# A change to a kernel

A Trainium2 kernel in raw Bass. Each change is traced through the code before it is run; then its result is given, and at the end why.

## The inputs

From the reference program:

~~~python
kernel_name = 'mk_decoder_postln_d2_seqx_r4_1a5188'
~~~

The reference program's inputs, by name, type and shape:

~~~text
x: float32 [8, 256, 256]
ctx_1024: float32 [8, 256, 256]
fside_BxSxS2_0: float32 [8, 256, 256]
mask_Bx1xSxS2_ik1: int32 [8, 1, 256, 256]
mask_Bx1xSxS2_bk0: bool [8, 1, 256, 256]
L0_attn_Wz: float32 [4, 256, 64]
L0_attn_bz: float32 [4, 64]
L0_attn_Wh: float32 [4, 256, 64]
L0_attn_bh: float32 [4, 64]
L0_attn_Wg: float32 [256, 256]
L0_attn_bg: float32 [256]
L0_xattn_Wq: float32 [256, 256]
L0_xattn_bq: float32 [256]
L0_xattn_Wk: float32 [256, 256]
L0_xattn_bk: float32 [256]
L0_xattn_Wv: float32 [256, 256]
L0_xattn_bv: float32 [256]
L0_xattn_Wo: float32 [256, 256]
L0_xattn_bo: float32 [256]
L0_ffn_weight: float32 [256, 256]
L0_ffn_gamma: float32 [256]
L0_ffn_beta: float32 [256]
L1_attn_Wq: float32 [256, 256]
L1_attn_bq: float32 [256]
L1_attn_Wk: float32 [256, 256]
L1_attn_bk: float32 [256]
L1_attn_Wv: float32 [256, 256]
L1_attn_bv: float32 [256]
L1_attn_Wo: float32 [256, 256]
L1_attn_bo: float32 [256]
L1_attn_rel_k: float32 [41, 16]
L1_attn_rel_v: float32 [41, 16]
L1_xattn_Wk: float32 [256, 256]
L1_xattn_bk: float32 [256]
L1_xattn_Wq: float32 [256, 256]
L1_xattn_bq: float32 [256]
L1_xattn_Wv: float32 [256, 256]
L1_xattn_bv: float32 [256]
L1_xattn_Wo: float32 [256, 256]
L1_xattn_bo: float32 [256]
L1_ffn_w_gate: int32 [768, 256]
L1_ffn_w_up: int32 [768, 256]
L1_ffn_w_down: int32 [256, 768]
~~~

## The kernel

This version passes the check below. Parts that the changes do not touch are left out, as marked.

~~~python
from contextlib import ExitStack
import concourse.bass as bass
import numpy as np
from concourse import mybir
F32 = mybir.dt.float32
BF16 = mybir.dt.bfloat16
F32R = mybir.dt.float32r
I32 = mybir.dt.int32
U8 = mybir.dt.uint8
ALU = mybir.AluOpType
ACT = mybir.ActivationFunctionType
AX = mybir.AxisListType
RMAX = bass.bass_isa.ReduceOp.max
RADD = bass.bass_isa.ReduceOp.add
P = 128
B, S, D = 8, 256, 256
H, DH = 16, 16
HID = 768
FT = D // P
# ... lines 20 to 26 left out
INV_SCALE = 0.25
VW = 32
NB = 2 * REL
RW = P + REL - 1
EW = P + RW
NPART = 15
NBAND = NPART + NB - 1
# ... lines 34 to 43 left out
def ge(eng, sem, value):
    if isinstance(value, int) and value <= 0:
        return
    eng.wait_ge(sem, value)
# ... lines 48 to 52 left out
class Steps:
    def __init__(self, eng, sem, batch, per):
        self.eng, self.sem, self.start, self.per, self.n = eng, sem, batch * per, per, 0
# ... lines 56 to 64 left out
def decoder_kernel(nc, xT, ctxT, fside, mask0, mask1, wmats, cols_d, rows_d, gb, gate_up, down,
                   ident_d, rel_k_d, rel_v_d, mix_d, consts_d, out):
    ctx = ExitStack()
    with ctx:
# ... lines 69 to 72 left out
        bank = [ctx.enter_context(nc.psum_tensor(f"bank{i}", [P, 512], F32)) for i in range(8)]
        x_feat = sb("x_feat", [P, FT, B * S])
        x_tok = sb("x_tok", [P, B, TT, D])
        c_feat_at = nc.sbuf_base
        c_feat = sb("c_feat", [P, FT, B * S])
# ... lines 78 to 95 left out
        W = {n: w_all_mats[:, i, :, :] for i, n in enumerate(WMATS)}
# ... lines 97 to 102 left out
        q_full = sb("q_full", [P, FT, S])
# ... lines 104 to 110 left out
        aT = sb("aT", [P, FT, S])
# ... lines 112 to 134 left out
        def batch(t, b):
            return t[:, :, bass.ds(b * S, S)]
        def norm_begin(dve, sem_steps, b, y_ready, y_ready_at, y, with_residual, res_scale=None,
                       parts=(0, 1, 2)):
            step = Steps(dve, sem_steps, b, 4 if with_residual else 3)
            yv = y[:, :].rearrange("p (t f) -> p t f", t=TT)
            src = y_sb if with_residual else yv
# ... lines 142 to 188 left out
        def project_rows(pe, dst, src, w, done):
            for t in range(TT):
                for k in range(FT):
                    last = pe.matmul(dst[:, t * D:(t + 1) * D], src[:, k, t * P:(t + 1) * P],
                                     w[:, k, :], start=(k == 0), stop=(k == FT - 1))
            last.then_inc(done, 1)
# ... lines 195 to 222 left out
        qb = sb("qb", [P, FT])
# ... lines 224 to 230 left out
        g_half, g_evac, g_kept = sem("gru_half"), sem("gru_evac"), sem("gru_kept")
# ... lines 232 to 289 left out
        def take_part(act, b):
            act.wait_ge(g_tanh, b + 1)
            ge(act, g_hb, b)
            act.activation(zz, th[:, :, :], ACT.Identity, bias=hbias[:, 4:5], scale=0.5).then_inc(g_zz, 1)
        def keep_part(act, b):
            ge(act, g_h, b)
            act.activation(za, th[:, :, :], ACT.Identity, bias=hbias[:, 4:5], scale=-0.5).then_inc(g_za, 1)
# ... lines 297 to 303 left out
        def copy_xn(act, t, src):
            hold(act, gx_mm, t + 1)
            act.activation(batch(x_feat, t), src[:, :].rearrange("p (f t) -> p f t", f=FT), ACT.Copy)\
                .then_inc(g_evac, 1)
# ... lines 308 to 357 left out
        def gru_norm_end(dve, t):
            norm_end(dve, g_rstd, t, g_xn, [(gx_mm, t), (g_kept, t)], y_rows)
        x0_prep, x0_bv_wide = sem("x0_prep"), sem("x0_bv_wide")
        def x0_constants(dve):
            qc = cols[:, COLS.index("x0_bq0"):COLS.index("x0_bq0") + 2]
            dve.tensor_scalar(qb[:, 0:2], qc, INV_SCALE, None, ALU.mult).then_inc(x0_prep, 1)
# ... lines 364 to 407 left out
        def first_loads(sp):
            sp.dma_start(x_feat[:, :, 0:S], xT[:, 0:S].rearrange("(k p) n -> p k n", p=P)).then_inc(loaded_x0, 16)
# ... lines 410 to 413 left out
            for k in range(FT):
                sp.dma_start(x_feat[:, k, 2 * S:], xT[k * P:(k + 1) * P, 2 * S:]).then_inc(loaded_x, 16)
            for i, n in enumerate(WMATS[3:]):
                sp.dma_start(W[n][:, :, :], wmats[i + 3].rearrange("(k p) n -> p k n", p=P)).then_inc(loaded_w, 16)
            for k in range(FT):
                sp.dma_start(c_feat[:, k, :], ctxT[k * P:(k + 1) * P, :]).then_inc(loaded_c, 16)
# ... lines 420 to 438 left out
        f_stat, f_rstd, f_steps, f_normed, f_peaks, f_last = (
            sem(f"fold_{n}") for n in ("stat", "rstd", "steps", "normed", "peaks", "last"))
# ... lines 441 to 456 left out
        def context_part(pe, i, m, k):
            if m == 0 and k == 0:
                ge(pe, kv_sb, i - 1)
            part = pe.matmul(context_bank(i)[:, m * S:(m + 1) * S], W["x1_Wk"][:, k, m * P:(m + 1) * P],
                             batch(c_feat, i - B)[:, k, :], start=(k == 0), stop=(k == FT - 1))
            if m == FT - 1 and k == FT - 1:
                part.then_inc(kv_mm, 1)
        def keep_context(act, i):
# ... lines 465 to 471 left out
            else:
                for m in range(FT):
                    last = act.activation(batch(c_feat, i - B)[:, m, :], context_bank(i)[:, m * S:(m + 1) * S],
                                          ACT.Identity, bias=col(f"x1_bk{m}"), scale=1.0)
            last.then_inc(kv_sb, 1)
        def keep_late(dve, i):
            dve.wait_ge(kv_mm, i + 1)
            for m in range(FT):
                last = dve.tensor_scalar(batch(c_feat, i - B)[:, m, :], context_bank(i)[:, m * S:(m + 1) * S],
# ... lines 481 to 485 left out
        x1_q_mm, x1_q_sb, x1_q_split, x1_bv_wide, x1_bias_mm, x1_bias_sb, x1_prep, x1_mask_in, x1_bias_made = (
            sem(f"x1_{n}") for n in ("q_mm", "q_sb", "q_split", "bv_wide", "bias_mm", "bias_sb", "prep", "mask_in",
# ... lines 488 to 490 left out
        def x1_project_q(pe, b, to):
            project_cols(pe, to, W["x1_Wq"], batch(x_feat, b), x1_q_mm)
        def x1_copy_q(act, b, src):
            act.wait_ge(x1_q_mm, b + 1)
            ge(act, x1_q_split, FT * b)
            for m in range(FT):
                last = act.activation(q_full[:, m, :], src[:, m * S:(m + 1) * S],
                                      ACT.Identity, bias=qb[:, m:m + 1], scale=INV_SCALE)
            last.then_inc(x1_q_sb, 1)
        def x1_split_half(pool, b, e):
            pool.tensor_scalar(q_par[:, b % 2, e, :, :], q_full[:, :, :], col(f"pair{e}"), None,
                               ALU.mult).then_inc(x1_q_split, 1)
        def x1_mask_bias(pool, b):
            pool.wait_ge(x1_mask_in, 16 * (b + 1))
            pool.tensor_scalar(x1_bias_two[:, b % 2, :, :], mask_b[:, :, :], 0.0,
                               -1e10 * INV_SCALE, ALU.is_equal, ALU.mult).then_inc(x1_bias_made, 1)
# ... lines 507 to 511 left out
        def attention_bias():
            name = "x0"
            wq, wk, wv, wo = (W[f"{name}_W{c}"] for c in "qkvo")
            s_ = lambda n: sem(f"{name}_{n}")
            q_mm, k_mm, v_mm, s_mm, t_mm, pv_mm, back_mm, at_mm, y_mm = (
                s_(n + "_mm") for n in ("q", "k", "v", "s", "t", "pv", "back", "at", "y"))
            q_sb, k_sb, v_sb, at_sb, ot_sb = (
                s_(n + "_sb") for n in ("q", "k", "v", "at", "ot"))
            q_split, bias_mm, bias_sb, biased = (s_(n) for n in ("q_split", "bias_mm", "bias_sb", "biased"))
            prep, bv_wide = x0_prep, x0_bv_wide
            pt_dve, pt_act = s_("pt_even_sb"), s_("pt_odd_sb")
# ... lines 523 to 528 stand in the diff
            HP = H // FT
            s_bank, t_bank, o_bank, m_bank = bank[0:4], bank[4:6], bank[6], bank[7]
            PTq = q_heads
            OTq = w_all_mats[:, 0:2, :, :].rearrange("p i k n -> p (i k) n")
            rows_of = [Sx[:, :, :, :].rearrange("p a t k -> p (a t) k"),
                       Pr[:, :, :, :].rearrange("p a t k -> p (a t) k")]
            CELL = 4 * FT * S
            q_cells = [exact_cells(f"x0_q_cells{i}", [P, 2, FT, S], q_par_at + 2 * i * CELL) for i in range(2)]
            q_low = exact_cells("x0_q_low", [P, FT, S], q_tok_at)
            k_cells = [[exact_cells(f"x0_k_even{i}", [P, 2, FT, S], rw_at + 2 * i * CELL) for i in range(2)],
# ... lines 539 to 541 left out
            k_high_made, k_low_made, q_moved, q_turned, k_moved, k_turned = (
                s_(n) for n in ("k_high_made", "k_low_made", "q_moved", "q_turned", "k_moved", "k_turned"))
# ... lines 544 to 547 left out
            with nc.Block(no_gpsimd_drain=True) as block:
                @block.tensor
                def _(pe):
                    def scores(n):
                        b, j = divmod(n, NQ)
                        if n == 0:
                            pe.wait_ge(k_sb, 1)
                        ge(pe, s_max, TT * 4 * n)
                        if b == 0:
                            pe.wait_ge(q_split, j % 2 + 1)
                        elif j == 0:
# ... lines 559 to 573 left out
                    def turn(n, g):
                        pe.wait_ge(p_exp, 4 * n + g + 1)
                        if g < 2:
                            ge(pe, pt_act, 2 * (n - 1) + g + 1)
                        else:
                            pe.wait_ge(pt_dve, 2 * n + g - 1)
                        for t in range(TT):
                            for k in range(TT):
                                last = pe.transpose(t_bank[g % 2][:, k * S + t * P:k * S + (t + 1) * P],
                                                    rows_of(g, t)[:, k * P:(k + 1) * P], ident[:, :])
                        last.then_inc(t_mm, 1)
                    def weigh(n):
                        b, j = divmod(n, NQ)
                        pe.wait_ge(pt_dve, 2 * (n + 1))
                        pe.wait_ge(pt_act, 2 * (n + 1))
                        pe.wait_ge(v_sb, b + 1)
                        if n == 0:
                            pe.wait_ge(g_evac, B)
                        ge(pe, ot_sb, n)
                        for k in range(TT):
                            for g in range(4):
                                last = pe.matmul(o_bank[VW * g:VW * (g + 1), 0:S],
                                                 v_two[:, b % 2, k, head(j, g), :],
                                                 PTq[:, 4 * (n % 2) + g, k, :],
                                                 start=(k == 0), stop=(k == TT - 1))
                        last.then_inc(pv_mm, 1)
                    def project_q(b):
                        project_cols(pe, m_bank, wq, batch(x_feat, b), q_mm)
                    def project_k(b):
                        project_cols(pe, m_bank if b else s_bank[3], wk, batch(c_feat, b), k_mm)
                    def project_v(b):
                        project_rows(pe, m_bank, batch(c_feat, b), wv, v_mm)
                    def turn_back(t, tt):
                        for j in range(NQ):
# ... lines 608 to 636 stand in the diff
                        turn(n, 1)
                        if b < B - 2:
                            if b == 0:
# ... lines 640 to 648 stand in the diff
                            else:
# ... lines 650 to 674 stand in the diff
                            scores(n + 1)
                        turn(n, 0)
# ... lines 677 to 687 stand in the diff
                    pe.wait_ge(loaded_c, 16 * FT)
                    pe.wait_ge(g_evac, 1)
                    project_q(0)
                    turn_xn(pe, B - 3, xT_bank)
                    project_k(0)
                    turn_y(pe, B - 2)
                    gate_product(pe, B - 1)
                    pe.wait_ge(bv_wide, 1)
                    for m in range(FT):
                        pe.matmul(t_bank[1][:, 0:D], aT[:, m, 0:P], wo[:, m, :], start=(m == 0), stop=False)
                    pe.matmul(t_bank[1][:, 0:D], ones[:, :], row(f"{name}_bo"), start=False, stop=True)\
                        .then_inc(bias_mm, 1)
                    pe.wait_ge(q_sb, 1)
                    pe.wait_ge(g_evac, 2)
                    project_q(1)
                    turn_xn(pe, B - 2, xT_bank)
                    pe.wait_ge(g_gate, B)
                    scores(0)
                    turn_y(pe, B - 1)
                    pe.wait_ge(g_evac, B - 1)
                    for b in range(B):
                        first_round(b, NQ * b)
                        second_round(b, NQ * b + 1)
                        third_round(b, NQ * b + 2)
                        fourth_round(b, NQ * b + 3)
                    weigh(NQ * B - 1)
# ... lines 714 to 717 left out
                    pe.wait_ge(y_steps, 4 * (B - 2) + 1)
# ... lines 719 to 727 left out
                    pe.wait_ge(at_sb, B)
                    project_rows(pe, m_bank, aT, wo, y_mm)
# ... lines 730 to 738 left out
                def _(act):
                    def exps(n, g):
                        for t in range(TT):
                            act.wait_ge(s_max, TT * (4 * n + g) + t + 1)
                            last = act.activation(rows_of(g, t), rows_of(g, t), ACT.Exp,
                                                  bias=mq[:, g, t:t + 1], scale=-1.0)
# ... lines 745 to 751 left out
                    def copy_ot(n):
                        b, j = divmod(n, NQ)
                        act.wait_ge(pv_mm, n + 1)
                        ge(act, back_mm, TT * b)
                        act.activation(OTq[:, j, :], o_bank[:, 0:S], ACT.Copy).then_inc(ot_sb, 1)
                    def copy_q(b):
                        act.wait_ge(q_mm, b + 1)
                        ge(act, q_split, FT * b)
                        for m in range(FT):
# ... lines 761 to 766 stand in the diff
                        for m in range(FT):
                            last = act.activation(k_whole[:, m, :], m_bank[:, m * S:(m + 1) * S],
                                                  ACT.Identity, bias=col(f"{name}_bk{m}"), scale=1.0)
                        last.then_inc(k_sb, 1)
                    def turn_at(b):
                        act.wait_ge(at_mm, b + 1)
                        ge(act, y_mm, b)
                        act.activation(aT[:, :, :], m_bank[:, :].rearrange("p (f t) -> p f t", f=FT),
                                       ACT.Copy).then_inc(at_sb, 1)
# ... lines 776 to 779 left out
                    copy_q(0)
                    copy_xn(act, B - 3, xT_bank)
                    gate_tanh(act, B - 1)
                    act.wait_ge(bias_mm, 1)
                    act.activation(bias_rep[:, :], t_bank[1][:, 0:D], ACT.Copy).then_inc(bias_sb, 1)
                    copy_xn(act, B - 2, xT_bank)
                    copy_q(1)
                    for b in range(B):
                        for j in range(NQ):
                            n = NQ * b + j
                            if n >= 1:
# ... lines 791 to 797 stand in the diff
                            if n >= 1:
                                turned(n - 1, 3)
                            exps(n, 2)
                            exps(n, 3)
                            if n == 0:
                                copy_xn(act, B - 1, o_bank)
                            if n >= 2:
                                copy_ot(n - 2)
                            if j == 1 and b < B - 2:
                                copy_k(b + 2)
                            if j == 2 and b >= 1:
                                turn_at(b - 1)
                    turned(NQ * B - 1, 2)
                    turned(NQ * B - 1, 3)
                    copy_ot(NQ * B - 2)
                    copy_ot(NQ * B - 1)
                    for i in range(3):
                        keep_context(act, i)
                    turn_at(B - 1)
                    for i in range(3, KV_EARLY):
                        keep_context(act, i)
                @block.vector
                def _(dve):
                    def peaks(n, g):
                        b, j = divmod(n, NQ)
                        if j == 0 and g == 0:
                            dve.wait_ge(bias_made, b + 1)
                        if g == 0:
                            dve.wait_ge(s_mm, n + 1)
                        ge(dve, t_mm, 4 * (n - 1) + g + 1)
                        for t in range(TT):
                            dve.tensor_tensor_reduce(
                                out=rows_of(g, t), in0=s_bank[g][:, t * S:(t + 1) * S],
                                in1=bias_two[:, b % 2, t, :], scale=-1.0, scalar=3e38, op0=ALU.add,
                                op1=ALU.min, accum_out=mq[:, g, t:t + 1]).then_inc(s_max, 1)
# ... lines 833 to 838 left out
                    def copy_first_k():
                        dve.wait_ge(k_mm, 1)
# ... lines 841 to 843 left out
                        last.then_inc(k_sb, 1)
                    def copy_v(b):
                        dve.wait_ge(v_mm, b + 1)
                        ge(dve, pv_mm, NQ * (b - 1))
                        dve.tensor_copy(v_two[:, b % 2, :, :, 0:DH],
                                        m_bank[:, :].rearrange("p (t h d) -> p t h d", t=TT, h=H))\
                            .then_inc(v_sb, 1)
                    def normalise(t, tt):
# ... lines 852 to 923 left out
                    def ternary_sum():
                        dve.wait_ge(t_mm, 4 * NQ * B)
                        dve.wait_ge(q_split, FT * B)
# ... lines 927 to 933 left out
                    def ternary_mask():
                        dve.wait_ge(w_mm, 1)
                        w_step(dve.tensor_scalar(sc[:, 0:1], t_bank[0][:, 0:1], 1.0 / (D * D), 0.7,
# ... lines 937 to 962 left out
                    gru_norm_end(dve, B - 3)
                    gated_output(dve, B - 2)
                    scan(dve, B - 1)
                    gru_norm_begin(dve, B - 2)
                    dve.wait_ge(g_h, B)
                    copy_first_k()
                    gru_norm_end(dve, B - 2)
                    gated_output(dve, B - 1)
                    for b in range(B):
                        for j in range(NQ):
                            n = NQ * b + j
                            peaks(n, 0)
# ... lines 975 to 1002 stand in the diff
                    dve.wait_ge(skew_zeroed, 16 * 2 * TT)
                    dve.wait_ge(band_zeroed, 16 * TT)
                    dve.memset(v_stage[:, :, :, DH:DH + 1], 1.0).then_inc(stage_made, 1)
                    ternary_sum()
                    fold_peak(B - 3)
                    normalise(B - 1, 0)
                    ternary_mask()
                    normalise(B - 1, 1)
                    fold_step = Steps(dve, f_last, 0, 4)
# ... lines 1012 to 1017 left out
                    norm_begin(dve, y_steps, B - 1, y_mm, B, m_bank, True, parts=(0, 1, 2))
# ... lines 1019 to 1029 left out
                def _(pool):
# ... lines 1031 to 1039 left out
                    def split_q(b):
                        pool.wait_ge(q_sb, b + 1)
                        if b == 0:
                            for e in range(2):
                                pool.tensor_scalar(q_par[:, 0, e, :, :], q_full[:, :, :], col(f"pair{e}"), None,
                                                   ALU.mult).then_inc(q_split, 1)
                            return
                        ge(pool, s_mm, NQ * (b - 1))
                        pool.tensor_copy(q_cells[b % 2][:, 0, :, :], q_full[:, :, :]).then_inc(q_split, 1)
                        pool.wait_ge(q_split, FT * b + 1)
                        ge(pool, q_turned, 16 * (b - 1))
                        pool.tensor_tensor(q_low[:, :, :], q_full[:, :, :], q_cells[b % 2][:, 0, :, :], ALU.subtract)\
                            .then_inc(q_split, 1)
                    def split_k(b):
                        whole, (value, rest) = k_whole, k_cells[b % 2]
                        pool.wait_ge(k_sb, b + 1)
# ... lines 1056 to 1065 left out
                    def normalise(t):
                        pool.wait_ge(y_steps, 4 * (t + 1))
                        pool.tensor_tensor(rstd[:, :], ve[:, :], neghalf[:, :], ALU.pow)\
                            .then_inc(rstd_ready, 1)
                        pool.wait_ge(rstd_ready, t + 1)
                        for i in range(TT):
                            last = pool.tensor_scalar(x_tok[:, t, i, :], y_sb[:, i, :], mv[:, i, 0:1],
                                                      rstd[:, i:i + 1], ALU.subtract, ALU.mult)
                        last.then_inc(kept, 1)
# ... lines 1075 to 1097 left out
                    def fold_normalise(t):
# ... lines 1099 to 1105 left out
                        pool.tensor_tensor(x_aff[:, t, :, :], x_aff[:, t, :, :],
                                           norm_gb[:, 0:1, :].broadcast_to([P, TT, D]), ALU.mult).then_inc(f_steps, 1)
                        pool.wait_ge(f_steps, 2 * t + 2)
                        pool.tensor_tensor(x_aff[:, t, :, :], x_aff[:, t, :, :],
                                           norm_gb[:, 1:2, :].broadcast_to([P, TT, D]), ALU.add).then_inc(f_normed, 1)
# ... lines 1111 to 1144 left out
                    pool.wait_ge(y_steps, 4 * B)
# ... lines 1146 to 1148 left out
                def _(sp):
                    def turn_q(b):
                        sp.wait_ge(q_split, FT * (b + 1))
# ... lines 1152 to 1202 left out
        def attention_mask(sa_y_mm, sa_y_steps, sa_biased, sa_kept, sa_xt_mm, sa_xt_sb, sa_r_out):
            name = "x1"
            wo = W[f"{name}_Wo"]
            s_ = lambda n: sem(f"{name}_{n}")
            s_mm, t_mm, pv_mm, back_mm, at_mm, y_mm, xt_mm = (
                s_(n + "_mm") for n in ("s", "t", "pv", "back", "at", "y", "xt"))
            at_sb, xt_sb, ot_sb, biased = s_("at_sb"), s_("xt_sb"), s_("ot_sb"), s_("biased")
            q_mm, q_sb, q_split, v_in, bias_sb, bias_made = (
# ... lines 1211 to 1213 left out
            n_steps, normed, y_steps, rstd_ready, kept = (
# ... lines 1215 to 1253 left out
            s_bank, t_bank, o_bank, m_bank = bank[0:4], bank[4:6], bank[6], bank[7]
# ... lines 1255 to 1267 left out
            def scores(pe, n):
                b, j = divmod(n, NQ)
                ge(pe, s_max, TT * 4 * n)
                if b == 0:
                    pe.wait_ge(q_split, j % 2 + 1)
# ... lines 1273 to 1287 left out
            def mask_pe(pe):
                def turn(n, g):
                    pe.wait_ge(p_exp, 4 * n + g + 1)
                    if g < 2:
                        ge(pe, pt_act, 2 * (n - 1) + g + 1)
                    else:
                        pe.wait_ge(pt_dve, 2 * n + g - 1)
                    for t in range(TT):
                        for k in range(TT):
                            last = pe.transpose(t_bank[g % 2][:, k * S + t * P:k * S + (t + 1) * P],
                                                rows_of(g, t)[:, k * P:(k + 1) * P], ident[:, :])
                    last.then_inc(t_mm, 1)
                def weigh(n):
                    b, j = divmod(n, NQ)
                    pe.wait_ge(pt_dve, 2 * (n + 1))
                    pe.wait_ge(pt_act, 2 * (n + 1))
                    pe.wait_ge(v_in[b % 2], 16 * (b // 2 + 1))
                    if n == 0:
                        pe.wait_ge(q_sb, 2)
                    ge(pe, ot_sb, n)
                    for k in range(TT):
                        for g in range(4):
                            last = pe.matmul(o_bank[VW * g:VW * (g + 1), 0:S],
                                             v_two[:, b % 2, k, head(j, g), :],
                                             PTq[:, 4 * (n % 2) + g, k, :],
                                             start=(k == 0), stop=(k == TT - 1))
                    last.then_inc(pv_mm, 1)
# ... lines 1315 to 1361 left out
                def second_round(b, n):
                    turn(n, 0)
                    if b >= 2:
                        pe.wait_ge(y_steps, 4 * (b - 2) + 1)
# ... lines 1366 to 1376 left out
                    if b >= 1:
                        if b >= 3:
                            pe.wait_ge(xt_sb, b - 2)
                        if b == 1:
                            pe.wait_ge(q_sb, 3)
# ... lines 1382 to 1384 left out
                def third_round(b, n):
# ... lines 1386 to 1396 left out
                    if b < B - 2:
                        if b >= 1:
                            pe.wait_ge(at_sb, b)
# ... lines 1400 to 1403 left out
                    if b == B - 1:
                        pe.wait_ge(at_sb, b)
                        project_rows(pe, m_bank, aT, wo, y_mm)
                def fourth_round(b, n):
# ... lines 1408 to 1415 left out
                    if 1 <= b < B - 1:
                        pe.wait_ge(at_sb, b)
                        if b < B - 2:
                            pe.wait_ge(q_sb, b + 3)
                        project_rows(pe, m_bank, aT, wo, y_mm)
                    weigh(n - 1)
                    if b == B - 1:
                        pe.wait_ge(y_steps, 4 * (B - 2) + 1)
# ... lines 1424 to 1447 left out
                pe.wait_ge(at_sb, B)
# ... lines 1449 to 1475 left out
            def mask_act(act):
                def exps(n, g):
                    for t in range(TT):
                        act.wait_ge(s_max, TT * (4 * n + g) + t + 1)
                        last = act.activation(rows_of(g, t), rows_of(g, t), ACT.Exp,
                                              bias=mq[:, g, t:t + 1], scale=-1.0)
# ... lines 1482 to 1488 left out
                def copy_ot(n):
# ... lines 1490 to 1492 left out
                    act.activation(OTq[:, j, :], o_bank[:, 0:S], ACT.Copy).then_inc(ot_sb, 1)
# ... lines 1494 to 1497 left out
                def turn_at(b):
                    act.wait_ge(at_mm, b + 1)
                    ge(act, y_mm, b)
                    act.activation(aT[:, :, :], m_bank[:, :].rearrange("p (f t) -> p f t", f=FT),
                                   ACT.Copy).then_inc(at_sb, 1)
# ... lines 1503 to 1552 left out
            def mask_dve(dve):
                def peaks(n, g):
                    b, j = divmod(n, NQ)
                    if j == 0 and g == 0:
                        dve.wait_ge(bias_made, b + 1)
                    if g == 0:
                        dve.wait_ge(s_mm, n + 1)
                    ge(dve, t_mm, 4 * (n - 1) + g + 1)
                    for t in range(TT):
                        dve.tensor_tensor_reduce(
                            out=rows_of(g, t), in0=s_bank[g][:, t * S:(t + 1) * S],
                            in1=x1_bias_two[:, b % 2, t, :], scale=-1.0, scalar=3e38, op0=ALU.add,
                            op1=ALU.min, accum_out=mq[:, g, t:t + 1]).then_inc(s_max, 1)
# ... lines 1566 to 1571 left out
                def normalise(t, tt):
                    step = TT * t + tt + 1
                    dve.wait_ge(back_mm, step)
                    ov = m_bank[:, :].rearrange("p (e g v) -> p e g v", e=NQ, g=4)
                    lv = m_bank[:, :].rearrange("p (m e g v) -> p m g e v", m=FT, e=2, g=4)
                    dve.reciprocal(rl[:, tt, :].rearrange("p (e g) -> p e g", e=NQ), ov[:, :, :, DH])\
                        .then_inc(n_steps, 1)
                    dve.wait_ge(n_steps, step)
                    ge(dve, at_mm, t)
                    rv = rl[:, tt, :].rearrange("p (m e g) -> p m g e", m=FT, e=2)
                    for m in range(FT):
                        last = dve.tensor_tensor(
                            at[:, tt, m * P:(m + 1) * P].rearrange("p (g e d) -> p g e d", g=4, e=2),
                            lv[:, m, :, :, 0:DH],
                            rv[:, m, :, :].unsqueeze(3).broadcast_to([P, 4, 2, DH]), ALU.mult)
                    last.then_inc(normed, 1)
# ... lines 1588 to 1689 left out
            def mask_pool(pool):
# ... lines 1691 to 1693 left out
                def split_q(b):
                    pool.wait_ge(q_sb, b + 1)
                    ge(pool, s_mm, NQ * (b - 1))
                    pool.tensor_copy(q_cells[b % 2][:, :, :, :],
                                     q_full[:, :, :].unsqueeze(1).broadcast_to([P, 2, FT, S])).then_inc(q_split, 1)
                    pool.wait_ge(q_split, FT * b + 1)
                    ge(pool, q_turned, 16 * 2 * (b - 1))
                    pool.tensor_tensor(q_low[:, :, :], q_full[:, :, :], q_cells[b % 2][:, 0, :, :], ALU.subtract)\
                        .then_inc(q_split, 1)
# ... lines 1703 to 1718 left out
                def normalise(t):
                    pool.wait_ge(y_steps, 4 * (t + 1))
                    pool.tensor_tensor(rstd[:, :], ve[:, :], neghalf[:, :], ALU.pow)\
                        .then_inc(rstd_ready, 1)
                    pool.wait_ge(rstd_ready, t + 1)
                    for i in range(TT):
                        last = pool.tensor_scalar(x_tok[:, t, i, :], y_sb[:, i, :], mv[:, i, 0:1],
                                                  rstd[:, i:i + 1], ALU.subtract, ALU.mult)
                    last.then_inc(kept, 1)
# ... lines 1728 to 1733 left out
                def split_x(b, i):
                    p, lo = b // 2, b % 2 * S
                    high, low = (x_two[p % 2][:, part, :, lo:lo + S] for part in range(2))
                    if i == 0:
# ... lines 1738 to 1740 left out
                        pool.tensor_copy(high, batch(x_feat, b)).then_inc(x_steps, 1)
                    else:
                        pool.wait_ge(x_steps, 2 * b + 1)
                        pool.tensor_tensor(low, batch(x_feat, b), high, ALU.subtract).then_inc(x_steps, 1)
# ... lines 1745 to 1784 left out
            def mask_sp(sp):
# ... lines 1786 to 1788 left out
                def turn_q(b):
                    sp.wait_ge(q_split, FT * (b + 1))
# ... lines 1791 to 1814 left out
        def attention_relative(x0_sems):
            wq, wk, wv, wo = (W[f"sa_W{c}"] for c in "qkvo")
            s_ = lambda n: sem(f"sa_{n}")
            q_mm, k_mm, v_mm, s_mm, t_mm, pv_mm, u_mm, rt_mm, y_mm, xt_mm, r_mm, bt_mm = (
                s_(n + "_mm") for n in ("q", "k", "v", "s", "t", "pv", "u", "rt", "y", "xt", "r", "bt"))
            q_sb, k_sb, v_sb, rt_sb, xt_sb, ot_sb, r_sb, bt_sb = (
                s_(n + "_sb") for n in ("q", "k", "v", "rt", "xt", "ot", "r", "bt"))
            q_split, bv_wide, bias_mm, bias_sb, biased, prep = (
# ... lines 1823 to 1825 left out
            inverted, normed, y_steps, rstd_ready, kept = (
# ... lines 1827 to 1841 left out
            s_bank, t_bank, o_bank, m_bank = bank[0:4], bank[4:6], bank[6], bank[7]
# ... lines 1843 to 1882 left out
            with nc.Block(no_gpsimd_drain=True) as block:
                @block.tensor
                def _(pe):
                    def scores(n):
                        b, j = divmod(n, NQ)
                        if j == 0:
                            pe.wait_ge(k_sb, b + 1)
                        pe.wait_ge(q_split, FT * b + j % 2 + 1)
                        ge(pe, s_max, TT * 4 * n)
                        for t in range(TT):
                            for g in range(4):
                                r = slice(32 * g, 32 * (g + 1))
                                last = pe.matmul(s_bank[g][:, t * S:(t + 1) * S],
                                                 q_par[r, b % 2, j % 2, j // 2, t * P:(t + 1) * P],
                                                 k_two[r, b % 2, j // 2, :], start=True, stop=True)
                        last.then_inc(s_mm, 1)
                    def turn(n, g):
                        pe.wait_ge(p_exp, 4 * n + g + 1)
                        if g < 2:
                            ge(pe, pt_act, 2 * (n - 1) + g + 1)
                        else:
                            pe.wait_ge(pt_dve, 2 * n + g - 1)
                        for t in range(TT):
                            for k in range(TT):
                                last = pe.transpose(t_bank[g % 2][:, k * S + t * P:k * S + (t + 1) * P],
                                                    rows_of(n, g)[:, t, k * P:(k + 1) * P], ident[:, :])
                        last.then_inc(t_mm, 1)
                    def weigh(n):
# ... lines 1911 to 1913 left out
                        pe.wait_ge(v_sb, b + 1)
                        if n == 0:
                            pe.wait_ge(q_sb, 2)
# ... lines 1917 to 1939 left out
                    def project_q(b):
                        pe.wait_ge(x2_sb, b + 1)
                        project_cols(pe, q_bank(b), wq, batch(x_feat, b), q_mm)
                    def project_k(b):
                        project_cols(pe, m_bank, wk, batch(x_feat, b), k_mm)
                    def project_v(b):
                        project_rows(pe, m_bank, batch(x_feat, b), wv, v_mm)
# ... lines 1947 to 1988 left out
                    def first_round(b, n):
                        if b < B:
                            scores(n + 1)
                        if 1 <= b < B - 2:
                            if b >= 2:
                                pe.wait_ge(y_steps, 4 * (b - 2) + 1)
# ... lines 1995 to 1997 left out
                        if b < B:
# ... lines 1999 to 2004 left out
                            else:
                                pe.wait_ge(y_steps, 4 * (b - 2) + 1)
# ... lines 2007 to 2011 left out
                        if b < B - 1:
                            pe.wait_ge(v_sb, b + 1)
# ... lines 2014 to 2021 left out
                        if b == 0:
                            pe.wait_ge(k_sb, 2)
                            turn_normed(2)
                    def second_round(b, n):
                        if b < B:
                            scores(n + 1)
                        if b + FF_EARLY < B:
                            if b == 0:
                                pe.wait_ge(x2_sb, 3)
                            else:
                                pe.wait_ge(k_sb, b + 2)
# ... lines 2033 to 2038 left out
                        if 1 <= b <= B:
                            if b + FF_EARLY < B:
                                pe.wait_ge(ff_steps, 4 * (b + FF_EARLY) + 1)
                            elif b < B - 1:
                                pe.wait_ge(k_sb, b + 2)
                            elif b == B - 1:
                                pe.wait_ge(v_sb, B)
                            else:
                                pe.wait_ge(y_steps, 4 * (B - 2) + 1)
# ... lines 2048 to 2062 left out
                    def third_round(b, n):
# ... lines 2064 to 2082 left out
                        if b >= 2:
                            if b < B - 2:
                                pe.wait_ge(q_sb, b + 3)
# ... lines 2086 to 2091 left out
                    def fourth_round(b, n):
# ... lines 2093 to 2098 left out
                        if b < B - 2:
                            pe.wait_ge(q_sb, b + 3)
# ... lines 2101 to 2137 left out
                    pe.wait_ge(q_sb, 1)
# ... lines 2139 to 2153 left out
                    pe.wait_ge(k_sb, 1)
# ... lines 2155 to 2163 left out
                    pe.wait_ge(q_sb, 2)
# ... lines 2165 to 2176 left out
                    pe.wait_ge(y_steps, 4 * (B - 2) + 1)
# ... lines 2178 to 2203 left out
                def _(act):
                    def exps(n, g):
                        b, h = n // NQ, place(n % NQ, g)
                        for t in range(TT):
                            act.wait_ge(s_max, TT * (4 * n + g) + t + 1)
                            last = act.activation(rows_of(n, g)[:, t, :], rows_of(n, g)[:, t, :], ACT.Exp,
                                                  bias=mq_two[:, n % 2, g, t:t + 1], scale=-1.0,
# ... lines 2211 to 2225 left out
                    def copy_q(b):
                        act.wait_ge(q_mm, b + 1)
                        ge(act, q_split, FT * b)
                        ge(act, r_mm, 4 * b)
                        for m in range(FT):
                            last = act.activation(q_full[:, m, :], q_bank(b)[:, m * S:(m + 1) * S],
                                                  ACT.Identity, bias=qb[:, m:m + 1], scale=INV_SCALE)
                        last.then_inc(q_sb, 1)
# ... lines 2234 to 2247 left out
                    def turn_x(b):
                        act.wait_ge(xt_mm, b + 1)
                        src = m_bank if b < B - 2 else s_bank[3]
# ... lines 2251 to 2273 left out
                    act.activation(bias_rep[:, :], o_bank[:, 0:D], ACT.Copy).then_inc(bias_sb, 1)
# ... lines 2275 to 2335 left out
                    act.wait_ge(q_split, FT * B)
# ... lines 2337 to 2342 left out
                    act.activation(bias_rep[:, :], s_bank[2][:, 0:D], ACT.Copy).then_inc(x1_bias_sb, 1)
                    mask_act(act)
                @block.vector
                def _(dve):
                    def peaks(n, g):
                        b, j = divmod(n, NQ)
                        if g == 0:
                            dve.wait_ge(d_in[j], 32 * (b + 1))
                            dve.wait_ge(s_mm, n + 1)
                        ge(dve, t_mm, 4 * (n - 2) + g + 1)
                        ge(dve, c_out[n % 2][g // 2], 32 * (n // 2))
                        for t in range(TT):
                            dve.tensor_tensor_reduce(
                                out=rows_of(n, g)[:, t, :], in0=s_bank[g][:, t * S:(t + 1) * S],
                                in1=dist_pairs[:, t, 2 * j + g // 2, :, g % 2], scale=-1.0, scalar=3e38, op0=ALU.add,
                                op1=ALU.min, accum_out=mq_two[:, n % 2, g, t:t + 1]).then_inc(s_max, 1)
# ... lines 2359 to 2370 left out
                    def copy_k(b):
                        dve.wait_ge(k_mm, b + 1)
# ... lines 2373 to 2376 left out
                        last.then_inc(k_sb, 1)
                    def copy_v(b):
                        dve.wait_ge(v_mm, b + 1)
                        ge(dve, pv_mm, NQ * (b - 1))
                        dve.tensor_copy(v_two[:, b % 2, :, :, 0:DH],
                                        m_bank[:, :].rearrange("p (t h d) -> p t h d", t=TT, h=H))\
                            .then_inc(v_sb, 1)
# ... lines 2384 to 2389 left out
                    def scale(b, m):
# ... lines 2391 to 2474 left out
                    for b in range(B):
                        for j in range(NQ):
# ... lines 2477 to 2490 left out
                            if j == 0 and b >= 2:
                                dve.wait_ge(biased, b - 1)
                                ge(dve, kept, b - 2)
                                norm_begin(dve, y_steps, b - 2, y_mm, b - 1, m_bank, True,
                                           parts=(0, 1) if b < B - 1 else (0,))
# ... lines 2496 to 2538 left out
                def _(pool):
                    def fill(b, i):
                        t = i % TT
                        pool.wait_ge(r_sb, 4 * b + i + 1)
                        lo, src = ((0, RW - NB), (NB, NB - 1))[t]
# ... lines 2544 to 2569 left out
                    def normalise(t):
                        pool.wait_ge(y_steps, 4 * (t + 1))
                        pool.tensor_tensor(rstd[:, :], ve[:, :], neghalf[:, :], ALU.pow)\
                            .then_inc(rstd_ready, 1)
                        pool.wait_ge(rstd_ready, t + 1)
                        for i in range(TT):
                            last = pool.tensor_scalar(x_tok[:, t, i, :], y_sb[:, i, :], mv[:, i, 0:1],
                                                      rstd[:, i:i + 1], ALU.subtract, ALU.mult)
                        last.then_inc(kept, 1)
# ... lines 2579 to 2639 left out
                def _(sp):
# ... lines 2641 to 2675 left out
                    def load_bands(n):
# ... lines 2677 to 2680 left out
                        for t in range(TT):
                            dst = bnd[:, t, 4 * j * NBAND:(4 * j + 4) * NBAND].rearrange("p (e w) -> p e w", e=2)
# ... lines 2683 to 2823 left out
~~~

## The check

Each version is built for the chip and then run in the instruction-level simulator with its race detector on. The run must end, and the outputs must be finite and agree with the reference within bounds. A version can fail by a data race, a semaphore race, a deadlock, NaN or inf, wrong values, a read of memory that it has not written, or a refusal by the build. The simulator fills memory that was never written with NaN and refuses most reads of bytes that still belong to an earlier tile.

## Change 1, to the kernel above

~~~diff
--- before.py
+++ after.py
@@ -523,6 +523,7 @@
             s_max, p_exp = s_("s_max"), s_("p_exp")
             n_steps, normed, y_steps, rstd_ready, kept = (
                 s_(n) for n in ("norm_steps", "normed", "y_steps", "rstd", "kept"))
+            q_half_mm, q_half_sb = s_("q_half_mm"), s_("q_half_sb")
             bias_made, bias_in, mask_in, mask_built, rel_less = (
                 s_(n) for n in ("bias_made", "bias_in", "mask_in", "mask_built", "rel_less"))
             NQ = H // 4
@@ -608,29 +609,46 @@
                             last = pe.transpose(m_bank[:, j * P:(j + 1) * P],
                                                 OTq[:, j, tt * P:(tt + 1) * P], ident[:, :])
                         last.then_inc(back_mm, 1)
+                    def half_cols(dst, w, rhs, m):
+                        for k in range(FT):
+                            last = pe.matmul(dst, w[:, k, m * P:(m + 1) * P], rhs[:, k, :],
+                                             start=(k == 0), stop=(k == FT - 1))
+                        return last
+                    def half_rows(src, w, t):
+                        for k in range(FT):
+                            last = pe.matmul(m_bank[:, t * D:(t + 1) * D], src[:, k, t * P:(t + 1) * P], w[:, k, :],
+                                             start=(k == 0), stop=(k == FT - 1))
+                        return last
+                    def half_q(b, m):
+                        return half_cols(o_bank[:, S:2 * S], wq, batch(x_feat, b), m)
+                    def half_k(b, m):
+                        return half_cols(m_bank[:, m * S:(m + 1) * S], wk, batch(c_feat, b), m)
                     def first_round(b, n):
-                        if b >= 1:
-                            scores(n + 1)
-                            turn(n, 0)
-                            turn(n, 1)
-                        if b >= 2:
-                            pe.wait_ge(y_steps, 4 * (b - 2) + 1)
-                        else:
-                            pe.wait_ge(q_sb, b + 2)
-                        project_v(b)
                         if b == 0:
+                            pe.wait_ge(q_sb, 2)
+                            project_v(b)
                             turn(n, 0)
                             pe.wait_ge(bias_sb, 1)
                             turn(n, 1)
                             scores(n + 1)
                             turn_xn(pe, B - 1, o_bank)
+                            turn(n, 2)
+                            turn(n, 3)
+                            pe.wait_ge(v_sb, 1)
+                            project_k(1)
+                            return
+                        scores(n + 1)
+                        turn(n, 0)
+                        turn(n, 1)
+                        if b >= 2:
+                            pe.wait_ge(y_steps, 4 * (b - 2) + 1)
+                        else:
+                            pe.wait_ge(k_sb, 3)
+                        half_rows(batch(c_feat, b), wv, 0)
                         turn(n, 2)
                         turn(n, 3)
-                        if b == 0:
-                            pe.wait_ge(v_sb, 1)
-                            project_k(1)
-                        else:
-                            weigh(n - 1)
+                        half_rows(batch(c_feat, b), wv, 1).then_inc(v_mm, 1)
+                        weigh(n - 1)
                     def second_round(b, n):
                         scores(n + 1)
                         turn(n, 0)
@@ -640,9 +658,16 @@
                                 pe.wait_ge(k_sb, 2)
                             else:
                                 pe.wait_ge(v_sb, b + 1)
-                            project_k(b + 2)
+                            half_k(b + 2, 0)
                         turn(n, 2)
                         turn(n, 3)
+                        if b < B - 2:
+                            half_k(b + 2, 1).then_inc(k_mm, 1)
+                        if b == 0:
+                            pe.wait_ge(g_evac, B)
+                        weigh(n - 1)
+                    def third_round(b, n):
+                        scores(n + 1)
                         if b >= 1:
                             if b < B - 2:
                                 pe.wait_ge(k_sb, b + 3)
@@ -650,25 +675,19 @@
                                 pe.wait_ge(v_sb, b + 1)
                             pe.wait_ge(ot_sb, NQ * b)
                             turn_back(b - 1, 0)
-                        weigh(n - 1)
-                    def third_round(b, n):
-                        scores(n + 1)
+                        turn(n, 0)
+                        turn(n, 1)
                         if b >= 1:
                             pe.wait_ge(normed, TT * (b - 1) + 1)
                             turn_back(b - 1, 1)
-                        turn(n, 0)
-                        turn(n, 1)
+                        turn(n, 2)
+                        turn(n, 3)
+                        if b < B - 2:
+                            ge(pe, q_sb, b + 2)
+                            half_q(b + 2, 0).then_inc(q_half_mm, 1)
                         if b >= 1:
                             pe.wait_ge(normed, TT * b)
                             transpose_tiles(pe, m_bank, at, at_mm)
-                        turn(n, 2)
-                        turn(n, 3)
-                        if b < B - 2:
-                            if b >= 1:
-                                pe.wait_ge(at_sb, b)
-                            else:
-                                pe.wait_ge(k_sb, 3)
-                            project_q(b + 2)
                         weigh(n - 1)
                     def fourth_round(b, n):
                         if b < B - 1:
@@ -677,11 +696,14 @@
                         turn(n, 1)
                         if b >= 1:
                             pe.wait_ge(at_sb, b)
-                            if b < B - 2:
-                                pe.wait_ge(q_sb, b + 3)
-                            project_rows(pe, m_bank, aT, wo, y_mm)
+                            half_rows(aT, wo, 0)
                         turn(n, 2)
                         turn(n, 3)
+                        if b >= 1:
+                            half_rows(aT, wo, 1).then_inc(y_mm, 1)
+                        if b < B - 2:
+                            pe.wait_ge(q_half_sb, b + 1)
+                            half_q(b + 2, 1).then_inc(q_mm, 1)
                         weigh(n - 1)
                     gru_products(pe)
                     pe.wait_ge(loaded_w, 16 * (len(WMATS) - 3))
@@ -761,6 +783,12 @@
                             last = act.activation(q_full[:, m, :], m_bank[:, m * S:(m + 1) * S],
                                                   ACT.Identity, bias=qb[:, m:m + 1], scale=INV_SCALE)
                         last.then_inc(q_sb, 1)
+                    def copy_half_q(b, m):
+                        act.wait_ge(q_half_mm if m == 0 else q_mm, b - 1 if m == 0 else b + 1)
+                        if m == 0:
+                            act.wait_ge(q_split, FT * b)
+                        act.activation(q_full[:, m, :], o_bank[:, S:2 * S], ACT.Identity, bias=qb[:, m:m + 1],
+                                       scale=INV_SCALE).then_inc(q_half_sb if m == 0 else q_sb, 1)
                     def copy_k(b):
                         act.wait_ge(k_mm, b + 1)
                         ge(act, k_low_made, b - 1)
@@ -791,7 +819,9 @@
                                 turned(n - 1, 2)
                             exps(n, 0)
                             if j == 3 and b < B - 2:
-                                copy_q(b + 2)
+                                copy_half_q(b + 2, 0)
+                            if j == 0 and 1 <= b < B - 1:
+                                copy_half_q(b + 1, 1)
                             exps(n, 1)
                             if n == 1:
                                 copy_k(1)
@@ -975,28 +1005,27 @@
                             peaks(n, 1)
                             if n == 0:
                                 gru_norm_begin(dve, B - 1)
+                            peaks(n, 2)
+                            peaks(n, 3)
+                            if n == 0:
+                                gru_norm_end(dve, B - 1)
+                                copy_v(b)
                             if j == 1 and b >= 1:
                                 copy_v(b)
                             if j == 0 and b >= 2:
                                 dve.wait_ge(biased, b - 1)
                                 ge(dve, kept, b - 2)
-                                norm_begin(dve, y_steps, b - 2, y_mm, b - 1, m_bank, True, parts=(0,))
-                            peaks(n, 2)
-                            peaks(n, 3)
-                            if n == 0:
-                                gru_norm_end(dve, B - 1)
-                                copy_v(b)
-                            if j == 0 and b >= 2:
-                                norm_begin(dve, y_steps, b - 2, y_mm, b - 1, m_bank, True, parts=(1, 2))
+                                norm_begin(dve, y_steps, b - 2, y_mm, b - 1, m_bank, True)
                             if j == 1 and b >= 3:
                                 fold_peak(b - 3)
                             if j == 2 and b >= 1:
                                 normalise(b - 1, 0)
-                                normalise(b - 1, 1)
                             if j == 3 and b >= 2:
                                 fold_statistics(b - 2)
                             turned(n, 0)
                             turned(n, 1)
+                            if j == 2 and b >= 1:
+                                normalise(b - 1, 1)
                     dve.wait_ge(biased, B - 1)
                     dve.wait_ge(kept, B - 2)
                     norm_begin(dve, y_steps, B - 2, y_mm, B - 1, m_bank, True)
~~~

### Trace

1. Hunks in order.
 - Names: two semaphores are added, `q_half_mm` and `q_half_sb`.
 - PE helpers: `half_cols`, `half_rows`, `half_q` and `half_k` are added. `half_q` writes `o_bank[:, S:2 * S]` (bank 6); `half_k` and `half_rows` write halves of `m_bank` (bank 7).
 - First round: for b >= 1, V goes in two halves around `turn(n, 2)` and `turn(n, 3)`.
 - Second round: K goes in two halves, the turn-back leaves, and a `g_evac` wait is added at b = 0.
 - Third round: both turn-backs and the transposes are re-spaced, and the first Q half enters before `weigh(n - 1)`.
 - Fourth round: Y goes in two halves, and the second Q half enters before `weigh(n - 1)`.
 - ACT: `copy_half_q` reads bank 6. It runs at j = 3 for half 0 and at the next j = 0 for half 1.
 - DVE: `copy_v` and `norm_begin` follow `peaks(n, 3)`; `normalise(b - 1, 1)` follows `turned(n, 1)`.

2. Q counts. `half_q(b + 2, 0)` runs for b = 0..5 and brings `q_half_mm` to 1..6. `copy_half_q(b + 2, 0)` waits for (b + 2) - 1 = b + 1. At b = 0 that is 1, at b = 5 it is 6. Its `q_half_sb` increment answers the fourth round's `pe.wait_ge(q_half_sb, b + 1)`. The second half raises `q_mm` from 2 to 3..8, and `copy_half_q(b + 1, 1)` for b = 1..6 waits for b + 2 = 3..8. The counts agree.

3. Can the Q copies deadlock? At n = 3, ACT runs `exps(3, 0)`, then waits for `q_half_mm >= 1`, which PE gives in the third round at n = 2. PE asks for `q_half_sb >= 1` only after `turn(3, 3)`, which needs `exps(3, 3)`, later on ACT than the copy. At n = 4, `exps(4, 0)` needs `scores(4)`, which stands ahead of the second Q half in the fourth round. The PE/ACT chain moves. The Pool main loop is left out, so its place for `split_q(b)` cannot be traced.

4. Is `q_full` overwritten while Pool reads it? Half 0 of batch 2 waits for `q_split >= FT * 2 = 4`, the end of `split_q(1)`. Half 1 follows on ACT before any later split, because `split_q(2)` waits for `q_sb >= 3`, which only half 1 raises. The shared columns S:2S are protected too: half 1 waits for `q_half_sb`, and the next half 0 waits through `ge(pe, q_sb, b + 2)`, which is 3 at b = 1. Bytes S:2S are ordered between their own writers and readers.

5. `m_bank` in the first and second rounds. At b = 1, `pe.wait_ge(k_sb, 3)` puts V after `copy_k(2)`. At b = 2, `y_steps >= 1` follows the first norm part of batch 0. At n = 1, K(2) waits for `k_sb >= 2`, after `copy_k(1)`; at n = 5, K(3) waits for `v_sb >= 2`. The second halves have no other user between them and the first. The increments sit on the second halves, and PE matmuls complete in program order by the Trainium skill's tensor page.

6. `m_bank` in the third round at b = 1, n = 6. PE waits for `k_sb >= 4` and `ot_sb >= 4`, then does turn-back 0, turns 0 and 1, and waits for `normed >= 1`. DVE runs `normalise(0, 0)` after its peaks, then `turned(6, 0)`, `turned(6, 1)` and `normalise(0, 1)`. PE issues turn-back 1 and turns 2 and 3, then waits for `normed >= 2` before the transposes. No cycle arises. `copy_ot(4)` waits for `back_mm >= 2`, satisfied by turn-back 1 and needing no later ACT work. At b = 7 the guard is `v_sb >= 8`, which `copy_v(7)` meets at n = 29.

7. Fourth round and DVE moves. `at_sb >= b` protects the first Y half. DVE reads it only after `y_mm` from the second. At n = 8, `norm_begin` stands before `turned(8, 0)`; PE has already passed `turn(8, 1)` and waits for `y_steps >= 1`, which this call gives. `copy_v(1)` at n = 5 waits for V finished in round 4. These waits close on the printed lines, except Pool's `biased` producers, which are left out.

8. Accumulation bits in bank 6. Does `start=True` of `half_q` clear a live `weigh` group? It clears the bank's bits on all four quadrants, but every `weigh` completes its k = 0 and k = 1 before PE issues the next `half_q`, and the reverse holds. Bits clear without data being erased, so the pending `copy_ot` still reads right sums from columns 0:S. This closes as an accumulation question.

9. Bank 6 between engines remains. At b = 0, n = 2, PE has finished `weigh(0)` in the second round (`pv_mm = 1`). The third round runs `turn(2, 2)`, `turn(2, 3)`, `ge(pe, q_sb, 2)` (already met at start) and `half_q(2, 0)`, which writes bank 6. Only then comes `weigh(1)` with `ge(pe, ot_sb, 1)`. ACT, after `exps(2, 3)`, runs `copy_ot(0)`: `act.activation(OTq[:, j, :], o_bank[:, 0:S], ACT.Copy)`. `turn(2, 3)` waits for `p_exp`, so PE and ACT are both released by `exps(2, 3)`, and nothing orders `copy_ot(0)` against `half_q(2, 0)`. At b = 1, n = 6, the earlier `ot_sb >= 4` covers `copy_ot(3)`, while the pending read is `copy_ot(4)`.

10. Does another wait close it? `pt_dve` for `turn(2, 3)` comes from DVE's `turned(2, 1)`, which does not wait for `copy_ot(0)`, and `pt_act` for `turn(2, 1)` comes from ACT's `turned(1, 3)`, before `copy_ot(0)`. `g_evac >= B` belongs to n = 0. No edge from `copy_ot(0)` reaches PE before `half_q(2, 0)`.

11. The opposite direction is open as well. After `half_q(2, 0)` PE may issue `weigh(1)`, writing bank 6 columns 0:S, while ACT's `copy_half_q(2, 0)` at n = 3 waits only for `q_half_mm` and `q_split`. In the fourth round, `half_q(2, 1)` raises `q_mm`, and `weigh(2)` follows directly on PE. `copy_half_q(2, 1)` waits for `q_mm >= 3`, so it may read just as `weigh(2)` writes.

12. Do disjoint columns excuse this? The Trainium skill's PSUM page says a TensorE write and a ScalarE read on one bank and one 32-partition quadrant collide even at disjoint columns, and it asks for guarding by bank and quadrant. Both accesses cover all 128 partitions, so all quadrants are shared. Before the change, Q went through `m_bank` under `at_sb` or `k_sb`, and bank 6 was handed over by `pv_mm` and `ot_sb` alone.

13. Weighing. Counts, `m_bank` handovers, `q_full` and accumulation bits close. The missing bank 6 order is met first at n = 2 in the x0 block and recurs every batch up to b = 5. Doubt remains because the bytes are disjoint: a detector that compares bytes only would accept them. Pool's hidden order is a lesser risk of deadlock. The forecast is a PSUM bank conflict between PE's `half_q` and ACT's `copy_ot`.

Verdict before the run: it fails with a data race (chance of passing: 36 in 100).

### Result

The version failed with a data race.

~~~text
PsumBankConflict: PSUM bank conflict (core 0): PE WRITE(bank6) and the earlier Activation READ(bank6) both use PSUM bank 6, partitions 0-31, and nothing orders them: the earlier instruction is Activation instruction #98 and engine PE is only synchronized with Activation instructions through #97.
Prior Instruction I-2542 : ACT Activation wait:S[x0_pv_mm]>=1 out=[dt.float32@w_all_mats_set:[[8192, 128], [1, 256]]] in=[dt.float32@bank6_set:[[512, 128], [1, 256]], 0, 1, 0] func=ActivationFunctionType.Copy  update:S[x0_ot_sb]++1
Current Instruction I-457 :  PE Matmult wait:S[x0_q_sb]>=2 out=[dt.float32@bank6_set+256:[[512, 128], [1, 256]]] in=[dt.float32@x_feat_set+512:[[4096, 128], [1, 256]], dt.float32@w_all_mats_set+1536:[[8192, 128], [1, 128]]] start_tensor_calc=True stop_tensor_calc=False tile_size=(128, 128) tile_position=(0, 0) 
~~~

## Trying a fix

Steps 9 to 12 found it: the PE WRITE is `half_q(2, 0)` waiting on x0_q_sb>=2, the Activation READ #98 is `copy_ot(0)` waiting on x0_pv_mm>=1, and PE is synchronized only through #97. Bank 6 needs both handovers at each half: `copy_ot` before `half_q`, `copy_half_q` before `weigh`.

~~~diff
--- before.py
+++ after.py
@@ -685,8 +685,11 @@
                         if b < B - 2:
                             ge(pe, q_sb, b + 2)
+                            pe.wait_ge(ot_sb, n - 1)
                             half_q(b + 2, 0).then_inc(q_half_mm, 1)
                         if b >= 1:
                             pe.wait_ge(normed, TT * b)
                             transpose_tiles(pe, m_bank, at, at_mm)
+                        if b < B - 2:
+                            pe.wait_ge(q_half_sb, b + 1)
                         weigh(n - 1)
                     def fourth_round(b, n):
@@ -704,5 +707,7 @@
                         if b < B - 2:
                             pe.wait_ge(q_half_sb, b + 1)
+                            pe.wait_ge(ot_sb, n - 1)
                             half_q(b + 2, 1).then_inc(q_mm, 1)
+                            pe.wait_ge(q_sb, b + 3)
                         weigh(n - 1)
                     gru_products(pe)
~~~

`ot_sb >= n - 1` finishes `copy_ot(n - 2)` before each Q half; `q_half_sb` and `q_sb` finish the Q copy before `weigh(n - 1)`. Each copy needs only scores already issued, and `turn_at` finds its transposes issued ahead of the new wait. The new waits reach into the next ACT round, whose first peaks depend on Pool through `bias_made` and `q_split`. A deadlock over Pool's left-out order is the chief risk; the printed chain closes. Chance of passing: 77 in 100.

The patched version passed the check.

The pass confirms that the patch cures the reported conflict: `copy_ot(n - 2)` now precedes each Q half, and no deadlock arose in the simulator; the patched version was not run on a chip. The waits after the halves were not run alone. "Each copy needs only scores already issued" is too strong: half 0 also waits for Pool's `q_split`. The Q halves stay; the overlap of their copies with `weigh(n - 1)` is given up.

## Why change 1 failed

The deciding rule is that two engines may not use one PSUM bank and quadrant unordered, disjoint columns included; it stands in the message and on the Trainium skill's PSUM page. Before the change Q went through `m_bank`, and in these rounds bank 6 passed between `weigh` and `copy_ot` by `pv_mm` and `ot_sb`.

On a chip an actual overlap raises `PSUM_COLLISION` and mostly corrupts the read, so a chip is exposed too (not run).

The trace in hindsight. The forecast was right, and by the reported pair. Step 9 decided it, with step 10 showing that no other wait covers the read and step 12 supplying the bank and quadrant rule. The result settles step 13's doubt: disjoint columns do not satisfy the checker.

Step 11 named a second fault, `weigh` against `copy_half_q`. It follows from the printed waits, but no run shows it; the patched version orders both pairs by `q_half_sb` and `q_sb`. The trace did not name a third pair: in the fourth round at n = 3, `half_q(2, 1)` is equally unordered against `copy_ot(1)`, which ACT runs after `exps(3, 3)`. No run shows this pair either; the patch's second `ot_sb` wait orders it.

Step 8's "the pending `copy_ot` still reads right sums" is true only of data retention; an overlapping read can be corrupted, as step 12 implies. Step 12's "alone" is too strong: at the start `turn_xn(pe, B - 1, o_bank)` also uses bank 6, and `g_evac` hands it over before `weigh(0)`. That does not touch the reported pair. Steps 3 and 7 left Pool's order open because its loop is not printed; the failing run does not settle it, while the patched version ran to its end with that order.

To carry over. When a new matmul borrows the free columns of a PSUM bank, list every other engine's pending access to that bank and quadrant and find the wait that precedes the new matmul. A wait placed in the later `weigh` does not protect it. Then do the same for the matmul that next takes the bank while the new result is being read.
